# A change to a kernel

A Trainium2 kernel in raw Bass for eight cores. Each change is traced through the code before it is run; then its result is given, and at the end why.

## The inputs

From the reference program:

~~~python
kernel_name = 'mk_vit_tower_d1_tok_img4096_r4_a9e5e8'
~~~

The reference program's inputs, by name, type and shape, before any split over the cores:

~~~text
x: float32 [32, 64, 64, 2]
L0_tok_A_abslog: float32 [64, 64]
L0_tok_A_phase: float32 [64, 64]
L0_attn_Wq: float32 [1024, 4096]
L0_attn_Wk: float32 [1024, 1024]
L0_attn_Wv: float32 [1024, 1024]
L0_attn_Wo: float32 [4096, 1024]
L0_ffn_gate_w: float32 [8, 1024]
L0_ffn_base_w: float32 [1024, 1024]
L0_ffn_base_b: float32 [1024]
L0_ffn_lora_A: float32 [8, 16, 1024]
L0_ffn_lora_B: float32 [8, 1024, 16]
~~~

## The kernel

This version passes the check below. Parts that the changes do not touch are left out, as marked.

~~~python
from contextlib import ExitStack
import numpy as np
import concourse.bass as bass
from concourse import mybir
F32 = mybir.dt.float32
F16 = mybir.dt.float16
BF16 = mybir.dt.bfloat16
ALU = mybir.AluOpType
ACT = mybir.ActivationFunctionType
X = mybir.AxisListType.X
CORES = 8
P = 128
BATCH, POS, NST = 32, 64, 64
SEQS = BATCH // CORES
HID = 1024
HALF = HID // 2
TOK = SEQS * POS
TILES = TOK // P
KC = HID // P
HEADS, KVH, DH = 32, 8, 128
GRP = HEADS // KVH
H2 = GRP // 2
QW, KVW = GRP * DH, 2 * DH
GW = QW + KVW
STEPS = KVH * TILES
# ... lines 26 to 28 left out
PARTS = (F16, BF16)
SCORE = 1.0 / float(np.sqrt(DH))
# ... lines 31 to 35 left out
HH = P // NST
HJ = POS // HH
CHUNK = 8
CHUNKS = HJ // CHUNK
MC = COARSE + 1
MAGIC = 12582912.0
PI = float(np.pi)
PAIRS = KC // 2
AUX = ["ag"] + [("base", c) for c in range(KC)] + ["lb"]
AUX_PER_GROUP = 2
PIECES = []
for g in range(KVH):
    PIECES += [("w", g, i) for i in range(PAIRS)] + (AUX[(g - 2) * AUX_PER_GROUP:(g - 1) * AUX_PER_GROUP] if g > 1 else [])
SPLIT_BY = {a: k + 1 for k, a in enumerate(PIECES)}
POOLED = [a[0] != "w" or (a[1] > 1 and a[2] == PAIRS - 1) for a in PIECES]
STAGE = 6
SLOT = 2 * GW
WO_N = HEADS // 2
WO_RING = 6
WO_LAG = 4
WO_EARLY = 3
def wo_slot(m):
    return m % WO_EARLY if m < 3 * WO_EARLY else m % (2 * WO_EARLY)
def wo_before(m):
    return max((x for x in range(m) if wo_slot(x) == wo_slot(m)), default=None)
WO_AHEAD = 4
WO_TAIL = {(-1, "t"): [(0, 0, 0)], (0, "kvB"): [(0, 0, 1)], (0, "t"): [(0, 1, 0), (0, 1, 1)], (0, "s"): [(0, 2, 0), (0, 2, 1)],
           (0, "v"): [(0, 3, 0)], (1, "qa"): [(0, 3, 1)], (1, "pt"): [(1, 0, 0), (1, 0, 1)]}
WO_ORDER = []
for x in range(WO_AHEAD, WO_N + WO_LAG):
    WO_ORDER += ([(1, x - WO_LAG)] if x > WO_AHEAD else []) + ([(0, x)] if x < WO_N else [])
def constants():
    p = np.arange(P)
    pos = p % POS
    inv = (1.0 / (np.float32(10000.0) ** (2.0 * np.arange(DH // 2, dtype=np.float32) / np.float32(DH)))).astype(np.float32)
    fr = pos[:, None].astype(np.float32) * inv[None, :]
    causal = pos[:, None] >= np.arange(POS)[None, :]
    s, t = p[:, None], p[None, :]
    mid = POS // 2 - 1
    cum = ((s % POS <= t % POS) * 1.0 - (s % POS <= mid) * 1.0) * (s // POS == t // POS) / 16.0
    mult = [FINE * a for a in range(COARSE)] + [1] + list(range(FINE))
    return {
        "ident": np.eye(P, dtype=np.float32),
        "rope": (np.sqrt(SCORE) * np.concatenate([np.cos(fr), np.sin(fr), -np.sin(fr)], axis=1)).astype(np.float32),
        "masks": np.concatenate([np.where(causal, 0.0, -BIG), (pos[:, None] <= np.arange(POS)[None, :]) * 1.0], axis=1).astype(np.float32),
# ... lines 81 to 86 left out
class Region:
    def __init__(self, tensor, words):
        self.tensor, self.words, self.used = tensor, words, 0
    def take(self, *shape, dt=F32):
        n = int(np.prod(shape))
        w = n if dt == F32 else n // 2
        assert self.used + w <= self.words, (self.used, w, self.words)
        flat = self.tensor[:, self.used:self.used + w]
        self.used += w
        if dt != F32:
            flat = flat.bitcast(dt)
        names = "abcde"[:len(shape)]
        return flat.rearrange(f"p ({' '.join(names)}) -> p {' '.join(names)}", **dict(zip(names, shape)))
def positive(eng, sem, value):
    if value > 0:
        eng.wait_ge(sem, value)
def tokens_stage(nc, io, m):
    sem = m.sem
    params_in, mult_in, c_in = sem("params_in"), sem("mult_in"), sem("c_in")
    mult_kept, angles, rounds, coarse_turns, fine_turns = (sem("t_" + n) for n in
        ("mult_kept", "angles", "rounds", "coarse_turns", "fine_turns"))
    dec_arg, dec_done, mags, coarse_trig, fine_trig = (sem("t_" + n) for n in
        ("dec_arg", "dec_done", "mags", "coarse_trig", "fine_trig"))
    link, powers_done, pre_kept, coeffs, fine_re, fine_im, q3_ready, g_pool, g_re, g_im = (sem("t_" + n) for n in
        ("link", "powers_done", "pre_kept", "coeffs", "fine_re", "fine_im", "q3_ready", "g_pool", "g_re", "g_im"))
    h_done = sem("h_done")
    m.h_copied = [sem(f"h_copied{hh}") for hh in range(HH)]
    m.tokens_made = g_im
    A = Region(m.work, m.work_words)
    params, cs = A.take(2, HJ), A.take(2, HJ, SEQS)
    mult = A.take(MC + FINE)
    u, small = A.take(HJ), A.take(11, HJ)
    t1, c1, d1, s1 = (A.take(HJ, MC) for _ in range(4))
    pre = A.take(HJ, COARSE)
    c2, d2, s2 = (A.take(HJ, FINE) for _ in range(3))
    prod, cf = A.take(2, HJ, SEQS), A.take(2, HJ, SEQS)
    B = Region(m.base, m.base_words)
    gre, gim = (B.take(HJ, SEQS, COARSE) for _ in range(2))
    q1, q4 = (B.take(CHUNK, SEQS, COARSE) for _ in range(2))
    q3, t2 = B.take(CHUNK, SEQS, COARSE), B.take(HJ, FINE)
    own = lambda hh: slice(hh * NST, (hh + 1) * NST)
    pH = lambda q, hh: m.bank[2 * (q % 2) + hh][own(hh)].rearrange("p (j c a) -> p j c a", j=CHUNK, c=SEQS)
    multP = m.bank[3][:, 0:MC + FINE]
    CUT = HALF // MC
    coarse_cut = ((slice(0, CUT), m.bank[0]), (slice(CUT, HJ), m.bank[6]))
    fineP = [m.bank[i][:].rearrange("p (j n) -> p j n", j=CHUNK) for i in (1, 2, 4, 5)]
    preP, pimP = (m.bank[i][:].rearrange("p (j n) -> p j n", j=HJ) for i in (4, 5))
    cosP = lambda q: m.bank[6 + q % 2][:].rearrange("p (j n) -> p j n", j=CHUNK)
    q2P = lambda q: m.bank[6 + q % 2][:].rearrange("p (j c a) -> p j c a", j=CHUNK, c=SEQS)
# ... lines 136 to 145 left out
    def sync(sp):
        sp.dma_start(params.rearrange("p a j -> p (a j)"), io["params"]).then_inc(params_in, 16)
        sp.dma_start(cs.rearrange("p r j c -> p (r j c)"), io["x"]).then_inc(c_in, 16)
    def decays(pool):
# ... lines 150 to 154 left out
    def factors(pool, q):
        pool.wait_ge(coeffs, 2)
        pool.wait_ge(pre_kept, 1)
        positive(pool, g_im, q)
# ... lines 159 to 166 left out
    def tensor(pe):
        for q in range(CHUNKS):
# ... lines 169 to 172 left out
            for hh in range(HH):
                positive(pe, m.h_copied[hh], q - 1)
            for jj in range(CHUNK):
                j = q * CHUNK + jj
                for i, (w, e) in enumerate(((gre, c2), (gim, s2))):
                    for hh in range(HH):
                        last = nc.tensor.matmul(pH(q, hh)[:, jj].rearrange("p c a -> p (c a)"), e[own(hh), j, :],
                                                w[own(hh), j].rearrange("p c a -> p (c a)"), start=(i == 0), stop=(i == 1),
                                                skip_group_check=True)
            last.then_inc(h_done, 1)
    a = nc.scalar.activation
    def keep_multipliers(act):
        act.wait_ge(mult_in, 16)
        a(multP, mult, ACT.Copy).then_inc(mult_kept, 1)
    def round_coarse(act):
        act.wait_ge(angles, 1)
        for js, to in coarse_cut:
            n = (js.stop - js.start) * MC
            last = a(to[:, 0:n].rearrange("p (j n) -> p j n", n=MC), t1[:, js, :], ACT.Identity, bias=m.magic[:])
# ... lines 192 to 202 left out
    def trig_coarse(act):
        act.wait_ge(coarse_turns, 1)
        a(c1, t1, ACT.Abs).then_inc(mags, 1)
        a(s1, t1, ACT.Sin, scale=-2 * PI)
        act.wait_ge(mags, 1)
        a(c1, c1, ACT.Sin, bias=m.halfpi[:], scale=-2 * PI).then_inc(coarse_trig, 1)
    def trig_fine(act, q):
# ... lines 210 to 213 left out
        positive(act, g_re, q - 1)
        positive(act, g_im, q - 1)
        a(cosP(q), c2[:, chunk(q), :], ACT.Sin, bias=m.halfpi[:], scale=-2 * PI).then_inc(fine_trig, 1)
    def keep_powers(act):
        act.wait_ge(powers_done, 1)
        a(pre, preP, ACT.Copy).then_inc(pre_kept, 1)
    def copied(q, hh):
        return m.hT[own(hh)].rearrange("p a (c j) -> p j c a", c=SEQS)[:, chunk(q)], pH(q, hh)
    def copy(act, q, hh):
        act.wait_ge(h_done, q + 1)
        dst, src = copied(q, hh)
        a(dst, src, ACT.Copy).then_inc(m.h_copied[hh], 1)
    def copy_dve(dve, q, hh):
# ... lines 227 to 229 left out
        dst, src = copied(q, hh)
        nc.vector.tensor_copy(dst, src).then_inc(m.h_copied[hh], 1)
    def vector(dve):
# ... lines 233 to 243 left out
        def turn(q):
# ... lines 245 to 247 left out
            v.scalar_tensor_tensor(t, flat(fineP[q]), MAGIC, t, ALU.subtract, ALU.subtract).then_inc(fine_turns, 1)
        def turn_coarse():
            dve.wait_ge(angles, 1)
            dve.wait_ge(rounds, 1)
            for js, at in coarse_cut:
                t = flat(t1[:, js, :])
                last = v.scalar_tensor_tensor(t, at[:, 0:(js.stop - js.start) * MC], MAGIC, t, ALU.subtract, ALU.subtract)
            last.then_inc(coarse_turns, 1)
        def factor(q):
# ... lines 257 to 262 left out
            v.tensor_tensor(gre[:, chunk(q)], q1, q2P(q), ALU.subtract).then_inc(g_re, 1)
# ... lines 264 to 276 left out
        v.tensor_tensor(t1, by_coarse(u), coarse_of(multP), ALU.mult).then_inc(angles, 1)
# ... lines 278 to 295 left out
        after(done(v.tensor_scalar(ar, ar, 1.0, None, ALU.subtract)))
# ... lines 297 to 306 left out
        after(done(v.tensor_tensor(n3, n3, n4, ALU.subtract)))
# ... lines 308 to 316 left out
        v.tensor_tensor(cf[:, 0], cf[:, 0], prod[:, 0], ALU.subtract)
# ... lines 318 to 323 left out
    return dict(multipliers=multipliers, sync=sync, decays=decays, factors=factors, tensor=tensor, keep_multipliers=keep_multipliers,
                round_coarse=round_coarse, round_fine=round_fine, decay_coarse=decay_coarse, decay_fine=decay_fine,
                trig_coarse=trig_coarse, trig_fine=trig_fine, keep_powers=keep_powers, copy=copy, copy_dve=copy_dve, vector=vector)
def norm_stage(nc, io, m):
    sem = m.sem
    rows_done, stats, var_ready, sd_ready, rs_ready, shift_ready, x_t, x_hi, x_lo = (sem("n_" + n) for n in
        ("rows_done", "stats", "var_ready", "sd_ready", "rs_ready", "shift_ready", "x_t", "x_hi", "x_lo"))
    xn_ready = [sem(f"n_xn_ready{t}") for t in range(TILES)]
    kept_rows = [sem(f"kept{t}") for t in range(TILES)]
# ... lines 333 to 336 left out
    xn = B.take(TILES, HID)
# ... lines 338 to 340 left out
    R = [m.bank[4 + i] for i in range(4)]
    pX = [[m.bank[2 * t + j][:].rearrange("p (c n) -> p c n", c=4) for j in range(2)] for t in range(TILES)]
    half = lambda j: slice(j * HALF, (j + 1) * HALF)
    def rows(pe):
        for hh in range(HH):
            pe.wait_ge(m.h_copied[hh], CHUNKS)
        for a in range(COARSE):
            last = nc.tensor.transpose(R[a // TURNS][:, (a % TURNS) * P:(a % TURNS + 1) * P], m.hT[:, a, :], m.ident[:])
            if a % TURNS == TURNS - 1:
                last.then_inc(rows_done, 1)
# ... lines 351 to 354 left out
    def keep(act, t, i):
        act.wait_ge(rows_done, i + 1)
        dst, src = kept(t, i)
        nc.scalar.activation(dst, src, ACT.Copy).then_inc(kept_rows[t], 1)
# ... lines 359 to 372 left out
    def normalise(dve):
# ... lines 374 to 379 left out
        for j in range(2):
            v.tensor_scalar(xn[:, 0, half(j)], m.ht[:, 0, half(j)], mv[:, 0, 0:1], rs[:, 0, :], ALU.subtract, ALU.mult).then_inc(xn_ready[0], 1)
# ... lines 382 to 385 left out
    def transposes(pe):
        for j in range(2):
            for t in range(TILES):
                pe.wait_ge(xn_ready[t], j + 1)
                for c in range(4 * j, 4 * j + 4):
                    last = nc.tensor.transpose(pX[t][j][:, c % 4, :], xn[:, t, c * P:(c + 1) * P], m.ident[:])
# ... lines 392 to 396 left out
    def high(act, j):
        for t in range(TILES):
            act.wait_ge(x_t, TILES * j + t + 1)
            nc.scalar.activation(columns(m.xh, t, j), features(t, j), ACT.Copy).then_inc(x_hi, 1)
    def low(dve, j):
        for t in range(TILES):
            dve.wait_ge(x_hi, TILES * j + t + 1)
            nc.vector.tensor_tensor(columns(m.xl, t, j), features(t, j), columns(m.xh, t, j), ALU.subtract).then_inc(x_lo, 1)
    return dict(rows=rows, keep=keep, moments=moments, variances=variances, root=root,
                normalise=normalise, normalise_act=normalise_act, transposes=transposes,
                high=high, low=low)
def weights_stage(nc, io, m):
    sem = m.sem
    w_in = [sem(f"w_in{i}") for i in range(STAGE)]
    w_high, w_pool, w_vec = sem("w_high"), sem("w_pool"), sem("w_vec")
    ring = Region(m.stage, STAGE * SLOT).take(STAGE, SLOT)
    def parts(k):
        piece = PIECES[k]
        if piece[0] == "w":
            _, g, i = piece
            dst = [m.Wg[g % 2][x][:, 2 * i:2 * i + 2, :].rearrange("p k n -> p (k n)") for x in range(2)]
            src = io["wqkv"][g, :, 2 * i * GW:(2 * i + 2) * GW]
        elif piece[0] == "base":
            c = piece[1]
            dst, src = [m.BT[x][:, c, :] for x in range(2)], io["base"][c]
        elif piece == "ag":
            dst, src = [m.AG[x].rearrange("p k n -> p (k n)") for x in range(2)], io["ag"]
        else:
            dst, src = m.LB, io["lb"]
        return ring[:, k % STAGE, 0:src.shape[-1]], dst, src
    def split(eng, count):
        positive(eng, w_pool, sum(POOLED[:max(count, 0)]))
        positive(eng, w_vec, count - sum(POOLED[:max(count, 0)]))
    def load(eng, k):
        staged, _, src = parts(k)
        split(eng, k - STAGE + 1)
        eng.dma_start(staged, src).then_inc(w_in[k % STAGE], 16)
    def high(act, k):
        staged, dst, _ = parts(k)
        act.wait_ge(w_in[k % STAGE], 16 * (k // STAGE + 1))
        if PIECES[k][0] == "w":
            positive(act, m.q_done, (PIECES[k][1] - 1) * TILES)
        nc.scalar.activation(dst[0], staged, ACT.Copy).then_inc(w_high, 1)
    def low_pool(pool, k):
        staged, dst, _ = parts(k)
        pool.wait_ge(w_high, k + 1)
        nc.gpsimd.tensor_tensor(dst[1], staged, dst[0], ALU.subtract).then_inc(w_pool, 1)
    def low(dve, k):
        staged, dst, _ = parts(k)
        dve.wait_ge(w_high, k + 1)
        nc.vector.tensor_tensor(dst[1], staged, dst[0], ALU.subtract).then_inc(w_vec, 1)
    m.weights_split = split
    return dict(load=load, high=high, low=low, low_pool=low_pool)
def wo_weights_stage(nc, io, m):
    sem = m.sem
    wo_in = [sem(f"wo_in{i}") for i in range(2 * WO_EARLY)]
    wo_high, wo_low = sem("wo_high"), sem("wo_low")
    m.wo_used = sem("wo_used")
    N = 2 * HID
    D = Region(m.work, m.work_words)
    m.late = D.take(WO_EARLY, N)
    m.late_words = D.used
    early = Region(m.stage, STAGE * SLOT).take(WO_EARLY, N)
# ... lines 460 to 462 left out
    m.WoS = [[halves[i // per].take(N, dt=dt) for dt in PARTS] for i in range(WO_RING)]
    def low_done(eng, x):
        eng.wait_ge(wo_low, x + 1)
    def load(eng, x):
        slot, before = wo_slot(x), wo_before(x)
        if before is not None:
            low_done(eng, before)
        elif slot < WO_EARLY:
            m.weights_split(eng, len(PIECES))
        else:
            eng.wait_ge(m.o_copied, STEPS)
        turn = sum(wo_slot(y) == slot for y in range(x))
        eng.dma_start(slots[slot].rearrange("p (i n) -> p i n", i=2), io["wo"][x]).then_inc(wo_in[slot], 16)
    def high(act, x):
        slot = wo_slot(x)
        act.wait_ge(wo_in[slot], 16 * sum(wo_slot(y) == slot for y in range(x + 1)))
        if x < WO_RING:
            act.wait_ge(m.q_done, STEPS - TILES if x < per else STEPS)
        else:
            act.wait_ge(m.wo_used, x - WO_RING + 1)
        nc.scalar.activation(m.WoS[x % WO_RING][0], slots[slot], ACT.Copy).then_inc(wo_high, 1)
    def low(dve, x):
        slot, part = wo_slot(x), m.WoS[x % WO_RING]
        dve.wait_ge(wo_high, x + 1)
        nc.vector.tensor_tensor(part[1], slots[slot], part[0], ALU.subtract).then_inc(wo_low, 1)
    return dict(load=load, high=high, low=low, low_done=low_done)
def attention_stage(nc, io, m):
# ... lines 490 to 513 stand in the diff
    own = lambda b: slice(b * POS, (b + 1) * POS)
    kv_done, kv_copied, q_done = sem("kv_done"), sem("kv_copied"), sem("q_done")
    qmax_ready, q_read, qexp_done, q_roped, qrs_ready, q_decayed = (sem(n) for n in
        ("qmax_ready", "q_read", "qexp_done", "q_roped", "qrs_ready", "q_decayed"))
    kmax_ready, kexp_done, k_terms, k_roped, krs_ready, k_decayed = (sem(n) for n in
# ... lines 519 to 533 stand in the diff
                if lag is None:
                    if n // TILES < KVH:
                        fns[name](n // TILES)
# ... lines 537 to 542 stand in the diff
        pool.wait_ge(m.consts_in, 48)
        nc.gpsimd.tensor_copy(m.maskb[:], masks[:, 0, :]).then_inc(mask_ready, 1)
    def tensor(pe, beside):
        mm = nc.tensor.matmul
        def project(out, g, t, cols, chunks):
            tok = slice(t * P, (t + 1) * P)
            for c in chunks:
                wv = [m.Wg[g % 2][i][:, c, cols] for i in range(2)]
                mm(out, xh[:, c, tok], wv[0], start=(c == 0), stop=False, skip_group_check=True)
                mm(out, xh[:, c, tok], wv[1], start=False, stop=False, skip_group_check=True)
                last = mm(out, xl[:, c, tok], wv[0], start=False, stop=(c == KC - 1), skip_group_check=True)
            return last
        def kv(g, t, pieces=range(PAIRS)):
            positive(pe, kv_copied, g)
            for i in pieces:
# ... lines 558 to 561 left out
            if PAIRS - 1 in pieces:
# ... lines 563 to 565 left out
                kv(0, 0)
            kv(g, 1)
        def kv_first(g):
            if g + 1 < KVH:
                kv(g + 1, 0, range(PAIRS // 2))
        def kv_first_rest(g):
            if g + 1 < KVH:
# ... lines 573 to 590 stand in the diff
        def q(n, p, chunks):
            return project(QP[p][:], n // TILES, n % TILES, slice(0, QW), chunks)
        def q_first(n, p):
            if n >= 2:
                pe.wait_ge(q_read, n - 1)
                pe.wait_ge(qexp_done, n - 1)
            q(n, p, range(KC // 2))
# ... lines 598 to 603 left out
        def cumulate(g):
            pe.wait_ge(gate_ready, g + 1)
            positive(pe, eG_done, g)
            positive(pe, kt_copied, TILES * g)
            mm(G.rearrange("p t d -> p (t d)"), cum[:], gate[:].rearrange("p t d -> p (t d)"), start=True, stop=True,
               skip_group_check=True).then_inc(G_done, 1)
        def scores(n, p):
            if n == 0:
# ... lines 612 to 625 stand in the diff
            last.then_inc(sc_done, 1)
        def p_transpose(n, p):
            pe.wait_ge(p_ready, n + 1)
            for hp in range(H2):
                last = mm(LT[:, 2 * hp:2 * hp + 2, :].rearrange("p h t -> p (h t)"), PR[:, p, 2 * hp:2 * hp + 2, :].rearrange("p b t -> p (b t)"),
                          ident[:], start=False, stop=True, is_transpose=True, skip_group_check=True)
            last.then_inc(pt_done, 1)
        def values(n, p):
            pe.wait_ge(pt_copied, n + 1)
            positive(pe, o_copied, n)
            for b in range(2):
                mm(OP[b].rearrange("p h t -> p (h t)"), V[own(b), (n // TILES) % 2, n % TILES, :], PT[own(b), p, :],
                   start=True, stop=True, skip_group_check=True).then_inc(o_done, 1)
        pe.wait_ge(m.consts_in, 48)
        run([("kvB", None), ("qa", 0), ("q5", 0), ("t", 1), ("q6", 0), ("pt", 2), ("qc", 0), ("s", 1), ("G", None), ("v", 2)],
            [("qa", 0), ("q5", 0), ("q6", 0), ("qc", 0), ("t", 1), ("pt", 2), ("kvA", None), ("kvR", None), ("s", 1), ("v", 2)],
            {"kvA": kv_first, "kvR": kv_first_rest, "kvB": kv_second, "qa": q_first, "G": cumulate, "q5": q_fifth, "q6": q_sixth, "qc": q_last, "t": transposes,
             "s": scores, "pt": p_transpose, "v": values}, beside)
    def scalar(act, beside):
        a = nc.scalar.activation
        def q_exp(n, p):
            act.wait_ge(q_done, n + 1)
            act.wait_ge(qmax_ready, n + 1)
            positive(act, q_decayed, n - 1)
            for h in range(GRP):
                last = a(E[:, p, h, :], QP[p][:, h * DH:(h + 1) * DH], ACT.Exp, bias=qnb[:, p, h:h + 1],
                         accum_out=qsum[:, p, h:h + 1])
            last.then_inc(qexp_done, 1)
        def s_exp(n, p):
            act.wait_ge(smax_ready, n + 1)
            positive(act, p_ready, n - 1)
            for j in range(4):
                last = a(Es[:, p, j, :], SC[:, j, :], ACT.Exp, bias=snb[:, p, j:j + 1], accum_out=ssum[:, p, j:j + 1])
            last.then_inc(sexp_done, 1)
        def kv_copy(g):
            act.wait_ge(kv_done, TILES * (g + 1))
            if g >= 2:
                act.wait_ge(k_roped, g - 1)
                act.wait_ge(gate_ready, g - 1)
                act.wait_ge(o_done, 2 * TILES * (g - 1))
            a(KV[:, g % 2], KVP, ACT.Copy).then_inc(kv_copied, 1)
        def gates(g):
            act.wait_ge(kv_copied, g + 1)
            positive(act, gate_ready, g)
# ... lines 670 to 673 left out
            a(kx, kx, ACT.Ln, bias=1.0).then_inc(kln_done, 1)
        def k_exp(g):
            act.wait_ge(kmax_ready, g + 1)
            positive(act, k_decayed, g)
            for t in range(TILES):
                last = a(Ek[:, t, :], K[:, g % 2, t, :], ACT.Exp, bias=knb[:, t:t + 1], accum_out=ksum[:, t:t + 1])
            last.then_inc(kexp_done, 1)
# ... lines 681 to 691 stand in the diff
            positive(act, k_decayed, g)
            a(eG[:, g % 2], G, ACT.Exp)
            a(eGn, G, ACT.Exp, scale=-1.0).then_inc(eG_done, 1)
        def o_copy(n, p):
            act.wait_ge(o_done, 2 * (n + 1))
            g, t = n // TILES, n % TILES
            for b in range(2):
# ... lines 699 to 707 stand in the diff
            for _ in range(len(dims) - len(table.shape)):
                table = table.unsqueeze(1)
            return table.broadcast_to(dims)
        cos, sines = rope[:, 0, :], rope[:, 1:3, :]
        def q_max(n, p):
            dve.wait_ge(q_done, n + 1)
            positive(dve, qexp_done, n - 1)
            v.tensor_reduce(qnb[:, p, :], QP[p][:].rearrange("p (h d) -> p h d", h=GRP), X, ALU.max, negate=True).then_inc(qmax_ready, 1)
        def q_rope(n, p):
            q4 = QP[p][:].rearrange("p (h x d) -> p h x d", h=GRP, x=2)
# ... lines 718 to 728 stand in the diff
            dve.wait_ge(qexp_done, n + 1)
            dve.wait_ge(eG_done, g + 1)
            v.reciprocal(qrs[:, p, :], qsum[:, p, :]).then_inc(qrs_ready, 1)
            dve.wait_ge(qrs_ready, n + 1)
            positive(dve, t_done, n - 1)
            for h in range(GRP):
                last = v.scalar_tensor_tensor(QD[:, p, h, :], E[:, p, h, :], qrs[:, p, h:h + 1], eG[:, g % 2, t, :], ALU.mult, ALU.mult)
            last.then_inc(q_decayed, 1)
        def s_max(n, p):
            dve.wait_ge(sc_done, n + 1)
            positive(dve, sexp_done, n - 1)
            v.tensor_reduce(snb[:, p, :], SC, X, ALU.max, negate=True).then_inc(smax_ready, 1)
        def s_prob(n, p):
# ... lines 742 to 744 left out
            positive(dve, pt_done, n - 1)
            v.tensor_tensor(PR[:, p], Es[:, p], srs[:, p, :].unsqueeze(2).broadcast_to([P, 4, POS]), ALU.mult).then_inc(p_ready, 1)
        def k_rope(g):
            Kg = K[:, g % 2]
            k4 = Kg.rearrange("p t (x d) -> p t x d", x=2)
            dims = [P, TILES, 2, DH // 2]
            dve.wait_ge(kv_copied, g + 1)
# ... lines 752 to 772 stand in the diff
            v.reciprocal(krs, ksum).then_inc(krs_ready, 1)
            dve.wait_ge(krs_ready, g + 1)
            positive(dve, t_done, TILES * (g - 1))
            for t in range(TILES):
                last = v.scalar_tensor_tensor(KD[:, g % 2, t, :], Ek[:, t, :], krs[:, t:t + 1], eGn[:, t, :], ALU.mult, ALU.mult)
            last.then_inc(k_decayed, 1)
        def pt_mask(n, p):
            dve.wait_ge(pt_done, n + 1)
            positive(dve, o_done, 2 * (n - 1))
# ... lines 782 to 791 stand in the diff
    D.used = m.late_words
    xn, lw = D.take(TILES, HID), D.take(TILES, NE, RANK)
    x2h, x2l = D.take(TILES, KC, P, dt=F16), D.take(TILES, KC, P, dt=F16)
    lwh, lwl = D.take(TILES, P, dt=F16), D.take(TILES, P, dt=F16)
    st, mv, sd, rs = D.take(TILES, 2, 6), D.take(TILES, 2), D.take(TILES, 1), D.take(TILES, 1)
    carry = D.take(1)
    lg, ew, sel, rank, wf = (D.take(TILES, NE) for _ in range(5))
    gt, eq = D.take(TILES, NE, NE), D.take(TILES, NE, NE)
    top, ntop, wsum, wr = (D.take(TILES, 1) for _ in range(4))
    Y = [[bank[0], bank[1]], [bank[3], bank[2]]]
    XT = [bank[i][:].rearrange("p (c n) -> p c n", c=4) for i in (5, 6)]
    F = [[bank[7], bank[4]], [bank[3], bank[2]]]
    LG, LWT = bank[0], bank[1]
    y_done = [sem(f"y_done{t}") for t in range(TILES)]
    h2_ready, stats, var_ready, sd_ready, rs_ready, xn_ready, hb_ready = (sem("o_" + n) for n in
        ("h2_ready", "stats", "var_ready", "sd_ready", "rs_ready", "xn_ready", "hb_ready"))
    x_t, x_hi, x_lo, lg_done, top_ready, ew_ready, lw_ready, lw_t, lw_hi, lw_lo, f_done, fin_ready, out_done = (sem("o_" + n) for n in
        ("x_t", "x_hi", "x_lo", "lg_done", "top_ready", "ew_ready", "lw_ready", "lw_t", "lw_hi", "lw_lo", "f_done", "fin_ready", "out_done"))
    link, link2 = sem("o_link"), sem("o_link2")
    cols = lambda y: slice(y * HALF, (y + 1) * HALF)
    def project(pe, t, x, ys=(0, 1)):
        for y in ys:
            if x == 0:
                if t == 0:
# ... lines 816 to 823 stand in the diff
            for i in range(2):
                head = 2 * x + i
                for part in range(2):
                    w = m.WoS[x % WO_RING][part][:, i * HID + y * HALF:i * HID + (y + 1) * HALF]
                    last = nc.tensor.matmul(Y[t][y][:], m.oT[:, t, head, :], w, start=(head == 0 and part == 0),
                                            stop=(head == HEADS - 1 and part == 1))
        if x == WO_N - 1:
# ... lines 831 to 833 left out
    def x_transpose(pe, t):
        pe.wait_ge(xn_ready, t + 1)
        if t == 0:
            pe.wait_ge(m.pt_copied, STEPS)
            pe.wait_ge(m.kt_copied, STEPS)
        positive(pe, x_lo, t)
        for c in range(KC):
            last = nc.tensor.transpose(XT[c // 4][:, c % 4, :], xn[:, t, c * P:(c + 1) * P], m.ident[:])
        last.then_inc(x_t, 1)
    def gates(pe, t):
        pe.wait_ge(x_lo, t + 1)
        pe.wait_ge(h2_ready, t + 1)
        positive(pe, lw_ready, t)
# ... lines 847 to 852 left out
    def base(pe, t, y):
        mm = nc.tensor.matmul
        if t == 0:
            pe.wait_ge(m.o_copied, STEPS)
            m.weights_split(pe, len(PIECES))
        for c in range(KC):
            mm(F[t][y][:], x2h[:, t, c, :], m.BT[0][:, c, cols(y)], start=(c == 0), stop=False)
            mm(F[t][y][:], x2h[:, t, c, :], m.BT[1][:, c, cols(y)], start=False, stop=False)
            mm(F[t][y][:], x2l[:, t, c, :], m.BT[0][:, c, cols(y)], start=False, stop=False)
    def lw_transpose(pe, t):
        pe.wait_ge(lw_ready, t + 1)
        positive(pe, lw_lo, t)
        nc.tensor.transpose(LWT[:, 0:P], lw[:, t].rearrange("p e r -> p (e r)"), m.ident[:]).then_inc(lw_t, 1)
# ... lines 866 to 874 left out
    def high(act, t):
        act.wait_ge(x_t, t + 1)
        for j in range(2):
            nc.scalar.activation(x2h[:, t, 4 * j:4 * j + 4, :], XT[j], ACT.Copy).then_inc(x_hi, 1)
# ... lines 879 to 881 left out
    def lw_high(act, t):
        act.wait_ge(lw_t, t + 1)
        nc.scalar.activation(lwh[:, t, :], LWT[:, 0:P], ACT.Copy).then_inc(lw_hi, 1)
# ... lines 885 to 897 left out
    def normalise(dve, t):
# ... lines 899 to 902 left out
        v.tensor_scalar(xn[:, t, :], m.ht[:, t, :], mv[:, t, 0:1], rs[:, t, :], ALU.subtract, ALU.mult).then_inc(xn_ready, 1)
# ... lines 904 to 906 left out
    def low(dve, t):
        for j in range(2):
            dve.wait_ge(x_hi, 2 * t + j + 1)
            last = v.tensor_tensor(x2l[:, t, 4 * j:4 * j + 4, :], XT[j], x2h[:, t, 4 * j:4 * j + 4, :], ALU.subtract)
        last.then_inc(x_lo, 1)
    def gating(dve, t):
        dve.wait_ge(lg_done, t + 1)
        count = [6 * t]
        def step(ins):
# ... lines 916 to 919 left out
        step(v.tensor_copy(l, LG[:, ER:AGW]))
# ... lines 921 to 923 left out
        step(v.tensor_tensor(eq[:, t], other, me, ALU.is_equal))
        v.tensor_scalar(ntop[:, t, :], top[:, t, :], -1.0, None, ALU.mult).then_inc(top_ready, 1)
        step(v.tensor_tensor(eq[:, t], eq[:, t], m.before[:], ALU.mult))
        step(v.tensor_tensor(gt[:, t], gt[:, t], eq[:, t], ALU.add))
        step(v.tensor_reduce(rank[:, t, :], gt[:, t], X, ALU.add))
        step(v.tensor_scalar(sel[:, t, :], rank[:, t, :], 1.5, None, ALU.is_lt))
    def weights(dve, t):
        dve.wait_ge(ew_ready, t + 1)
        count = [4 * t]
        def step(ins):
# ... lines 934 to 936 left out
        step(v.tensor_tensor(ew[:, t, :], ew[:, t, :], sel[:, t, :], ALU.mult))
        step(v.tensor_reduce(wsum[:, t, :], ew[:, t, :], X, ALU.add))
        step(v.reciprocal(wr[:, t, :], wsum[:, t, :]))
        step(v.tensor_scalar(wf[:, t, :], ew[:, t, :], wr[:, t, :], LORA_SCALE, ALU.mult, ALU.mult))
        v.tensor_tensor(lw[:, t], LG[:, 0:ER].rearrange("p (e r) -> p e r", e=NE), wf[:, t, :].unsqueeze(2).broadcast_to([P, NE, RANK]),
                        ALU.mult).then_inc(lw_ready, 1)
    def lw_low(dve, t):
        dve.wait_ge(lw_hi, t + 1)
        v.tensor_tensor(lwl[:, t, :], LWT[:, 0:P], lwh[:, t, :], ALU.subtract).then_inc(lw_lo, 1)
# ... lines 946 to 957 left out
    return dict(project=project, x_transpose=x_transpose, gates=gates, base=base, lw_transpose=lw_transpose, lora=lora,
# ... lines 959 to 961 left out
def build(nc, io):
    with ExitStack() as ctx:
        m = Names()
        m.sb = lambda name, shape, dt=F32: ctx.enter_context(nc.sbuf_tensor(name, shape, dt))
        m.sem = lambda name: ctx.enter_context(nc.semaphore(name))
        m.work_words, m.base_words = 11264, KC * HID
        m.work, m.base = m.sb("work", [P, m.work_words]), m.sb("base_parts", [P, m.base_words])
        m.stage = m.sb("stage", [P, STAGE * SLOT])
        m.Wg_words = [m.sb(f"group{i}", [P, KC * GW]) for i in range(2)]
        m.oT_words = m.sb("oT", [P, TILES * HEADS * P // 2])
        m.Wg = [[r.take(KC, GW, dt=dt) for dt in PARTS] for r in (Region(w, KC * GW) for w in m.Wg_words)]
        base = Region(m.base, m.base_words)
        m.BT = [base.take(KC, HID, dt=dt) for dt in PARTS]
        m.hT = Region(m.oT_words, COARSE * SEQS * HJ).take(COARSE, SEQS * HJ)
        m.oT = m.oT_words[:].bitcast(BF16).rearrange("p (t h n) -> p t h n", t=TILES, h=HEADS)
        m.ht = m.sb("h_rows", [P, TILES, HID])
        m.xh, m.xl = m.sb("x_high", [P, KC, TOK], F16), m.sb("x_low", [P, KC, TOK], F16)
        m.AG = [m.sb(f"ag_part{i}", [P, KC, AGW], dt)[:] for i, dt in enumerate(PARTS)]
        m.LB = [m.sb(f"lb_part{i}", [P, HID], dt)[:] for i, dt in enumerate(PARTS)]
        m.ident, m.rope, m.masks = m.sb("ident", [P, P]), m.sb("rope", [P, 3, DH // 2]), m.sb("masks", [P, 2, POS])
        m.identb, m.maskb = m.sb("ident_bf16", [P, P], BF16), m.sb("mask_bf16", [P, POS], BF16)
        m.cum, m.before, m.bias = m.sb("cum", [P, P]), m.sb("before", [P, NE, NE]), m.sb("bias", [P, HID])
        m.eps, m.halfpi, m.magic = m.sb("eps", [P, 1]), m.sb("halfpi", [P, 1]), m.sb("magic", [P, 1])
        m.bank = [ctx.enter_context(nc.psum_tensor(f"bank{i}", [P, HALF], F32)) for i in range(8)]
        m.consts_in, m.ident_in, late_in, small = m.sem("consts_in"), m.sem("ident_in"), m.sem("late_in"), m.sem("small")
        tok = tokens_stage(nc, io, m)
        norm = norm_stage(nc, io, m)
        m.q_done = None
        wts = weights_stage(nc, io, m)
# ... lines 991 to 1004 stand in the diff
        @block.sync
        def _(sp):
            tok["sync"](sp)
            sp.dma_start(m.ident[:], io["ident"]).then_inc(m.ident_in, 16)
            for k in range(PAIRS):
                wts["load"](sp, k)
            sp.dma_start(m.rope[:].rearrange("p a b -> p (a b)"), io["rope"]).then_inc(m.consts_in, 16)
            sp.dma_start(m.masks[:].rearrange("p a b -> p (a b)"), io["masks"]).then_inc(m.consts_in, 16)
# ... lines 1013 to 1020 stand in the diff
                out["store"](sp, t)
            out["stored"](sp)
        @block.gpsimd
        def _(pool):
            tok["decays"](pool)
            for q in range(CHUNKS):
                tok["factors"](pool, q)
            att["constants_low"](pool)
            for n, k in aside:
                pool.wait_ge(m.q_done, n + 1)
                wts["low_pool"](pool, k)
# ... lines 1032 to 1035 left out
        def _(pe):
            tok["tensor"](pe)
            pe.wait_ge(m.ident_in, 16)
            norm["rows"](pe)
            norm["transposes"](pe)
            def between(n, name):
                for t, x, y in WO_TAIL.get((n - STEPS, name), []):
                    out["project"](pe, t, x, (y,))
            att["tensor"](pe, between)
            for t, x in WO_ORDER:
                if (t, x) == (1, WO_N - 1):
                    out["x_transpose"](pe, 0)
                out["project"](pe, t, x)
            out["gates"](pe, 0)
# ... lines 1050 to 1054 left out
            out["gates"](pe, 1)
# ... lines 1056 to 1060 left out
        def _(act):
# ... lines 1062 to 1077 left out
            for q in range(CHUNKS):
# ... lines 1079 to 1081 left out
                wts["high"](act, q)
# ... lines 1083 to 1090 left out
            def between(n, name):
                for k in highs.get((n, name), []):
                    wts["high"](act, k)
                for x in wo_highs.get((n, name), []):
                    wo["high"](act, x)
            for i in range(PAIRS):
                wts["high"](act, SPLIT_BY[("w", 1, i)] - 1)
            att["scalar"](act, between)
            for x in range(WO_RING, WO_N):
                wo["high"](act, x)
# ... lines 1101 to 1110 left out
        def _(dve):
# ... lines 1112 to 1115 left out
            wts["low"](dve, 0)
            for q in range(CHUNKS // 2, CHUNKS):
                tok["copy_dve"](dve, q, 1)
            wts["low"](dve, 1)
# ... lines 1120 to 1124 left out
            for j in range(2):
                norm["low"](dve, j)
                wts["low"](dve, PAIRS // 2 + j)
            def between(n, name):
                for k in lows.get((n, name), []):
                    wts["low"](dve, k)
                for x in wo_lows.get((n, name), []):
                    wo["low"](dve, x)
            for i in range(PAIRS):
                wts["low"](dve, SPLIT_BY[("w", 1, i)] - 1)
            att["vector"](dve, between)
            for x in range(WO_RING, WO_N):
                wo["low"](dve, x)
# ... lines 1138 to 1152 left out
def kernel(x, L0_tok_A_abslog, L0_tok_A_phase, L0_attn_Wq, L0_attn_Wk, L0_attn_Wv, L0_attn_Wo, L0_ffn_gate_w, L0_ffn_base_w,
# ... lines 1154 to 1157 left out
    rows = lambda w, n: w.reshape(-1, P, n)
# ... lines 1159 to 1163 left out
    shared = {
        "wqkv": wqkv,
        "wo": np.asarray(L0_attn_Wo).reshape(WO_N, 2, P, HID).transpose(0, 2, 1, 3),
        "base": rows(np.asarray(L0_ffn_base_w).T, HID),
# ... lines 1168 to 1176 left out
    io = {k: nc.dram_tensor(f"in_{k}", a.shape, mybir.dt.from_np(a.dtype), kind="ExternalInput").ap() for k, a in maps[0].items()}
    io["out"] = nc.dram_tensor("out_rows", (TOK, HID), F32, kind="ExternalOutput").ap()
# ... lines 1179 to 1181 left out
    rows = np.concatenate([done.results[i]["out_rows"].reshape(1, HH, SEQS, HJ, HID) for i in range(CORES)], axis=0)
    return rows.transpose(0, 2, 1, 3, 4).reshape(BATCH, POS, HID)
~~~

## The check

Each version is built for the chip and then run in the instruction-level simulator with its race detector on. The run must end, and the outputs must be finite and agree with the reference within bounds. A version can fail by a data race, a semaphore race, a deadlock, NaN or inf, wrong values, a read of memory that it has not written, or a refusal by the build. The simulator fills memory that was never written with NaN and refuses most reads of bytes that still belong to an earlier tile.

## Change 1, to the kernel above

~~~diff
--- before.py
+++ after.py
@@ -490,24 +490,25 @@
     sem, bank = m.sem, m.bank
     ident, rope, masks, cum, xh, xl = m.ident, m.rope, m.masks, m.cum, m.xh, m.xl
     W = Region(m.work, m.work_words)
+    QRS, QT = W.take(2, GRP, DH, dt=F16), W.take(2, 2, GRP, POS, dt=F16)
+    KRS, KRT = W.take(2, TILES, DH, dt=F16), W.take(2, 2, TILES, P, dt=F16)
     KV = W.take(2, TILES, KVW)
     K, V = KV[:, :, :, 0:DH], KV[:, :, :, DH:KVW]
     kx, gate, Ek, eGn = (W.take(TILES, DH) for _ in range(4))
-    eG, KR, KD = (W.take(2, TILES, DH) for _ in range(3))
+    eG, KD = (W.take(2, TILES, DH) for _ in range(2))
     kt1, kt2 = (W.take(TILES, 2, DH // 2) for _ in range(2))
     qnb, qsum, qrs = (W.take(2, GRP) for _ in range(3))
     knb, ksum, krs = (W.take(TILES) for _ in range(3))
     snb, ssum, srs = (W.take(2, 4) for _ in range(3))
-    E, QR, QD = (W.take(2, GRP, DH) for _ in range(3))
+    E, QD = (W.take(2, GRP, DH) for _ in range(2))
     t1, t2 = (W.take(GRP, 2, DH // 2) for _ in range(2))
-    QT, ET = W.take(2, 2, GRP, POS, dt=F16), W.take(2, GRP, POS)
-    KRT, KDT = W.take(2, P, dt=F16), W.take(P)
+    KDT, ET = W.take(P), W.take(2, GRP, POS)
     Es, PR = (W.take(2, 4, POS) for _ in range(2))
     PT = W.take(2, H2 * P)
     QP, KVP = bank[0:2], bank[2][:].rearrange("p (t d) -> p t d", t=TILES)
-    TQ, TE = (bank[i][:].rearrange("p (h d) -> p h d", h=GRP) for i in (3, 4))
+    TE = bank[3][:].rearrange("p (h d) -> p h d", h=GRP)
     KG = bank[5][:].rearrange("p (i d) -> p i d", i=4)
-    G, KRP, KDP = KG[:, 0:TILES, :], KG[:, TILES, :], KG[:, TILES + 1, :]
+    G, KDP = KG[:, 0:TILES, :], KG[:, TILES, :]
     SC = bank[6][:, 0:4 * POS].rearrange("p (j t) -> p j t", j=4)
     LT = bank[6][:, 4 * POS:].rearrange("p (h t) -> p h t", h=GRP)
     OP = [bank[i][:, 0:GRP * POS].rearrange("p (h t) -> p h t", h=GRP) for i in (7, 4)]
@@ -519,15 +520,15 @@
         ("kmax_ready", "kexp_done", "k_terms", "k_roped", "krs_ready", "k_decayed"))
     kabs_done, knegexp_done, kln_done, gate_ready, G_done, eG_done = (sem(n) for n in
         ("kabs_done", "knegexp_done", "kln_done", "gate_ready", "G_done", "eG_done"))
-    t_done, kt_done, qt_copied, kt_high, kt_copied, qt_low = (sem(n) for n in
-        ("t_done", "kt_done", "qt_copied", "kt_high", "kt_copied", "qt_low"))
+    t_done, kt_done, qt_copied, kt_copied = (sem(n) for n in ("t_done", "kt_done", "qt_copied", "kt_copied"))
+    qr_high, qr_low, qt_in, kr_high, kr_low, kt_in = (sem(n) for n in ("qr_high", "qr_low", "qt_in", "kr_high", "kr_low", "kt_in"))
     sc_done, smax_ready, sexp_done, srs_ready, p_ready = (sem(n) for n in
         ("sc_done", "smax_ready", "sexp_done", "srs_ready", "p_ready"))
     pt_done, pt_copied, o_done, o_copied = (sem(n) for n in ("pt_done", "pt_copied", "o_done", "o_copied"))
     mask_ready = sem("mask_ready")
     m.kv_copied, m.q_done, m.o_copied, m.q_read, m.qexp_done, m.qt_copied = (
         kv_copied, q_done, o_copied, q_read, qexp_done, qt_copied)
-    m.kt_copied, m.pt_copied, m.qt_low = kt_copied, pt_copied, qt_low
+    m.kt_copied, m.pt_copied = kt_copied, pt_copied
     def run(even, odd, fns, beside):
         for n in range(STEPS + 3):
             for name, lag in (odd if n % 2 else even):
@@ -537,6 +538,16 @@
                 elif 0 <= n - lag < STEPS:
                     fns[name](n - lag, (n - lag) % 2)
                 beside(n, name)
+    def turned(sp, n):
+        g = n // TILES
+        if n % TILES == 0:
+            sp.wait_ge(kr_low, g + 1)
+            positive(sp, sc_done, TILES * (g - 1))
+            sp.dma_start(KRT[:, g % 2].rearrange("p x t n -> p (x t) n"), KRS.rearrange("p x t d -> p (x t d)"), transpose=True).then_inc(kt_in, 16)
+        sp.wait_ge(qr_low, n + 1)
+        positive(sp, sc_done, n)
+        for b in range(2):
+            sp.dma_start(QT[:, b].rearrange("p x h n -> p (x h) n"), QRS[own(b)].rearrange("p x h d -> p (x h d)"), transpose=True).then_inc(qt_in, 16)
     def constants_low(pool):
         pool.wait_ge(m.ident_in, 16)
         nc.gpsimd.tensor_copy(m.identb[:], ident[:]).then_inc(mask_ready, 1)
@@ -573,18 +584,11 @@
                 kv(g + 1, 0, range(PAIRS // 2, PAIRS))
         def transposes(n, p):
             g, t = n // TILES, n % TILES
-            pe.wait_ge(q_roped, n + 1)
             pe.wait_ge(q_decayed, n + 1)
-            pe.wait_ge(k_roped, g + 1)
             pe.wait_ge(k_decayed, g + 1)
-            positive(pe, qt_copied, 2 * n)
+            positive(pe, qt_copied, n)
             positive(pe, kt_copied, n)
-            positive(pe, qt_low, n)
-            positive(pe, o_copied, n - 1)
-            nc.tensor.transpose(KRP, KR[:, g % 2, t, :], ident[:])
             nc.tensor.transpose(KDP, KD[:, g % 2, t, :], ident[:]).then_inc(kt_done, 1)
-            for h in range(GRP):
-                nc.tensor.transpose(TQ[:, h, :], QR[:, p, h, :], ident[:])
             for h in range(GRP):
                 last = nc.tensor.transpose(TE[:, h, :], QD[:, p, h, :], ident[:])
             last.then_inc(t_done, 1)
@@ -612,14 +616,15 @@
                 pe.wait_ge(mask_ready, 2)
             positive(pe, pt_copied, n)
             mm(SC, m.identb[:], m.maskb[:].unsqueeze(1).broadcast_to([P, 4, POS]), start=True, stop=False, skip_group_check=True)
-            pe.wait_ge(qt_copied, 2 * (n + 1))
-            pe.wait_ge(qt_low, n + 1)
-            pe.wait_ge(kt_copied, n + 1)
+            pe.wait_ge(qt_in, 32 * (n + 1))
+            pe.wait_ge(kt_in, 16 * (n // TILES + 1))
             for hp in range(H2):
                 for b in range(2):
-                    rows = lambda x: QT[:, x, b, 2 * hp:2 * hp + 2, :].rearrange("p h t -> p (h t)")
+                    rows = lambda x: QT[:, b, x, 2 * hp:2 * hp + 2, :].rearrange("p h t -> p (h t)")
                     for i, (x, y) in enumerate(((0, 0), (0, 1), (1, 0))):
-                        mm(SC[:, 2 * hp + b, :], rows(x), KRT[:, y, own(b)], start=False, stop=(i == 2), skip_group_check=True)
+                        mm(SC[:, 2 * hp + b, :], rows(x), KRT[:, (n // TILES) % 2, y, n % TILES, own(b)], start=False, stop=(i == 2), skip_group_check=True)
+            pe.wait_ge(qt_copied, n + 1)
+            pe.wait_ge(kt_copied, n + 1)
             for b in range(2):
                 last = mm(LT[own(b)].rearrange("p h t -> p (h t)"), KDT[:, own(b)], ET[:, b].rearrange("p h t -> p (h t)"),
                           start=True, stop=True, skip_group_check=True)
@@ -681,11 +686,17 @@
         def t_copy(n, p):
             act.wait_ge(kt_done, n + 1)
             positive(act, sc_done, n)
-            a(KRT[:, 0, :], KRP, ACT.Copy)
-            a(KDT, KDP, ACT.Copy).then_inc(kt_high, 1)
+            a(KDT, KDP, ACT.Copy).then_inc(kt_copied, 1)
             act.wait_ge(t_done, n + 1)
-            for src, dst in ((TQ, QT[:, 0]), (TE, ET)):
-                a(dst.rearrange("p b h t -> p h b t"), src[:].rearrange("p h (b t) -> p h b t", b=2), ACT.Copy).then_inc(qt_copied, 1)
+            a(ET.rearrange("p b h t -> p h b t"), TE[:].rearrange("p h (b t) -> p h b t", b=2), ACT.Copy).then_inc(qt_copied, 1)
+        def q_high(n, p):
+            act.wait_ge(q_roped, n + 1)
+            positive(act, qt_in, 32 * n)
+            a(QRS[:, 0].rearrange("p h d -> p (h d)"), t1[:].rearrange("p h x d -> p (h x d)"), ACT.Copy).then_inc(qr_high, 1)
+        def k_high(g):
+            act.wait_ge(k_roped, g + 1)
+            positive(act, kt_in, 16 * g)
+            a(KRS[:, 0].rearrange("p t d -> p (t d)"), kt1[:].rearrange("p t x d -> p (t x d)"), ACT.Copy).then_inc(kr_high, 1)
         def decays(g):
             act.wait_ge(G_done, g + 1)
             positive(act, q_decayed, TILES * (g - 1))
@@ -699,9 +710,9 @@
                 dst = m.oT[:, :, g * GRP:(g + 1) * GRP, (2 * t + b) * HJ:(2 * t + b + 1) * HJ]
                 last = a(dst, OP[b].rearrange("p h (x j) -> p x h j", x=HH), ACT.Copy, scale=0.5)
             last.then_inc(o_copied, 1)
-        run([("kvc", None), ("kg", None), ("tc", 1), ("ke", None), ("qe", 0), ("d", None), ("o", 2), ("se", 1)],
-            [("tc", 1), ("qe", 0), ("o", 2), ("se", 1)],
-            {"kvc": kv_copy, "kg": gates, "ke": k_exp, "d": decays, "qe": q_exp, "tc": t_copy, "se": s_exp, "o": o_copy}, beside)
+        run([("kvc", None), ("kg", None), ("tc", 1), ("kh", None), ("ke", None), ("qe", 0), ("d", None), ("o", 2), ("se", 1), ("qh", 0)],
+            [("tc", 1), ("qe", 0), ("o", 2), ("se", 1), ("qh", 0)],
+            {"kh": k_high, "qh": q_high, "kvc": kv_copy, "kg": gates, "ke": k_exp, "d": decays, "qe": q_exp, "tc": t_copy, "se": s_exp, "o": o_copy}, beside)
     def vector(dve, beside):
         v = nc.vector
         def rope_tab(table, dims):
@@ -718,11 +729,11 @@
             dims = [P, GRP, 2, DH // 2]
             dve.wait_ge(qexp_done, n + 1)
             positive(dve, q_roped, n)
+            positive(dve, qr_low, n)
             v.tensor_tensor(t1[:], q4, rope_tab(cos, dims), ALU.mult)
             v.tensor_tensor(t2[:, :, ::-1, :], q4, rope_tab(sines, dims), ALU.mult).then_inc(q_read, 1)
             dve.wait_ge(q_read, n + 1)
-            positive(dve, t_done, n - 1)
-            v.tensor_tensor(QR[:, p].rearrange("p h d -> p (h d)"), t1[:].rearrange("p h x d -> p (h x d)"),
+            v.tensor_tensor(t1[:].rearrange("p h x d -> p (h x d)"), t1[:].rearrange("p h x d -> p (h x d)"),
                             t2[:].rearrange("p h x d -> p (h x d)"), ALU.add).then_inc(q_roped, 1)
         def q_decay(n, p):
             g, t = n // TILES, n % TILES
@@ -752,21 +763,23 @@
             positive(dve, kexp_done, g)
             v.tensor_reduce(knb, Kg, X, ALU.max, negate=True).then_inc(kmax_ready, 1)
             positive(dve, k_roped, g)
+            positive(dve, kr_low, g)
             v.tensor_tensor(kt1[:], k4, rope_tab(cos, dims), ALU.mult)
             v.tensor_tensor(kt2[:, :, ::-1, :], k4, rope_tab(sines, dims), ALU.mult).then_inc(k_terms, 1)
             dve.wait_ge(k_terms, g + 1)
-            positive(dve, t_done, TILES * (g - 1))
-            v.tensor_tensor(KR[:, g % 2].rearrange("p t d -> p (t d)"), kt1[:].rearrange("p t x d -> p (t x d)"),
+            v.tensor_tensor(kt1[:].rearrange("p t x d -> p (t x d)"), kt1[:].rearrange("p t x d -> p (t x d)"),
                             kt2[:].rearrange("p t x d -> p (t x d)"), ALU.add).then_inc(k_roped, 1)
             dve.wait_ge(kln_done, g + 1)
             positive(dve, G_done, g)
             v.scalar_tensor_tensor(gate, Kg, 0.0, kx, ALU.min, ALU.subtract).then_inc(gate_ready, 1)
-        def t_low(n, p):
-            dve.wait_ge(kt_high, n + 1)
-            v.tensor_tensor(KRT[:, 1, :], KRP, KRT[:, 0, :], ALU.subtract).then_inc(kt_copied, 1)
-            dve.wait_ge(qt_copied, 2 * n + 1)
-            v.tensor_tensor(QT[:, 1].rearrange("p b h t -> p h b t"), TQ[:].rearrange("p h (b t) -> p h b t", b=2),
-                            QT[:, 0].rearrange("p b h t -> p h b t"), ALU.subtract).then_inc(qt_low, 1)
+        def q_low(n, p):
+            dve.wait_ge(qr_high, n + 1)
+            v.tensor_tensor(QRS[:, 1].rearrange("p h d -> p (h d)"), t1[:].rearrange("p h x d -> p (h x d)"),
+                            QRS[:, 0].rearrange("p h d -> p (h d)"), ALU.subtract).then_inc(qr_low, 1)
+        def k_low(g):
+            dve.wait_ge(kr_high, g + 1)
+            v.tensor_tensor(KRS[:, 1].rearrange("p t d -> p (t d)"), kt1[:].rearrange("p t x d -> p (t x d)"),
+                            KRS[:, 0].rearrange("p t d -> p (t d)"), ALU.subtract).then_inc(kr_low, 1)
         def k_decay(g):
             dve.wait_ge(kexp_done, g + 1)
             dve.wait_ge(eG_done, g + 1)
@@ -782,10 +795,10 @@
             v.scalar_tensor_tensor(PT[:, p, :].rearrange("p (h t) -> p h t", h=GRP), LT, BIG,
                                    masks[:, 1, :].unsqueeze(1).broadcast_to([P, GRP, POS]), ALU.min, ALU.mult).then_inc(pt_copied, 1)
         dve.wait_ge(m.consts_in, 48)
-        run([("kr", None), ("ptm", 2), ("tl", 1), ("qm", 0), ("sm", 1), ("qr", 0), ("kd", None), ("qd", 0), ("sp", 1)],
-            [("qm", 0), ("ptm", 2), ("tl", 1), ("qr", 0), ("qd", 0), ("sm", 1), ("sp", 1)],
-            {"kr": k_rope, "kd": k_decay, "qm": q_max, "qr": q_rope, "qd": q_decay, "sm": s_max, "sp": s_prob, "ptm": pt_mask, "tl": t_low}, beside)
-    return dict(tensor=tensor, scalar=scalar, vector=vector, constants_low=constants_low)
+        run([("kr", None), ("ptm", 2), ("qm", 0), ("sm", 1), ("kl", None), ("qr", 0), ("kd", None), ("qd", 0), ("sp", 1), ("ql", 0)],
+            [("qm", 0), ("ptm", 2), ("qr", 0), ("qd", 0), ("sm", 1), ("ql", 0), ("sp", 1)],
+            {"kl": k_low, "ql": q_low, "kr": k_rope, "kd": k_decay, "qm": q_max, "qr": q_rope, "qd": q_decay, "sm": s_max, "sp": s_prob, "ptm": pt_mask}, beside)
+    return dict(tensor=tensor, scalar=scalar, vector=vector, constants_low=constants_low, turned=turned)
 def output_stage(nc, io, m, wo):
     sem, bank = m.sem, m.bank
     D = Region(m.work, m.work_words)
@@ -816,8 +829,7 @@
                     pe.wait_ge(m.q_read, STEPS - 1 + y)
                     pe.wait_ge(m.qexp_done, STEPS - 1 + y)
                 else:
-                    pe.wait_ge(m.qt_copied, 2 * STEPS)
-                    pe.wait_ge(m.qt_low, STEPS)
+                    pe.wait_ge(m.qt_copied, STEPS)
                     pe.wait_ge(m.kv_copied, KVH)
             pe.wait_ge(m.o_copied, ((2 * x + 1) // GRP + 1) * TILES)
             wo["low_done"](pe, x)
@@ -991,14 +1003,16 @@
         att = attention_stage(nc, io, m)
         wo = wo_weights_stage(nc, io, m)
         out = output_stage(nc, io, m, wo)
-        highs, lows, aside = {}, {}, []
+        highs, lows, aside, loads = {}, {}, [], {}
         for g in range(2, KVH):
             n = (g - 1) * TILES
             w = [SPLIT_BY[("w", g, i)] - 1 for i in range(PAIRS)]
             aux = [k for k in range(w[-1] + 1, w[-1] + 1 + AUX_PER_GROUP) if k < len(PIECES) and PIECES[k][0] != "w"]
-            highs.update({(n - 1, "o"): w[:1], (n - 1, "se"): w[1:2], (n, "se"): w[2:], (n + 1, "qe"): aux})
+            highs.update({(n - 1, "o"): w[:1], (n - 1, "se"): w[1:2], (n, "qh"): w[2:], (n + 1, "qh"): aux})
             lows.update({(n - 1, "sm"): w[:1], (n, "kr"): w[1:2], (n, "sp"): w[2:3]})
             aside += [(n + 1, w[3])] + [(n + 2, k) for k in aux]
+            for step, pieces in ((n - 1, w[:2]), (n, w[2:3]), (n + 1, w[3:]), (n + 2, aux)):
+                loads.setdefault(step, []).extend(k + STAGE for k in pieces if k + STAGE < len(PIECES))
         wo_highs = {(STEPS - 2, "kg"): [0], (STEPS - 2, "se"): [1], (STEPS - 1, "tc"): [2], (STEPS - 1, "se"): [3], (STEPS, "tc"): [4], (STEPS, "se"): [5]}
         wo_lows = {(STEPS - 2, "kr"): [0], (STEPS - 1, "qd"): [1], (STEPS - 1, "sp"): [2], (STEPS, "sm"): [3], (STEPS + 1, "ptm"): [4, 5]}
         block = ctx.enter_context(nc.Block())
@@ -1013,8 +1027,12 @@
             sp.dma_start(m.cum[:], io["cum"]).then_inc(m.consts_in, 16)
             sp.dma_start(m.before[:].rearrange("p a b -> p (a b)"), io["before"]).then_inc(late_in, 16)
             sp.dma_start(m.bias[:], io["base_b"].rearrange("(a n) -> a n", a=1).broadcast_to([P, HID])).then_inc(late_in, 16)
-            for k in range(PAIRS, len(PIECES)):
+            for k in range(PAIRS, 2 * PAIRS + STAGE):
                 wts["load"](sp, k)
+            for n in range(STEPS):
+                att["turned"](sp, n)
+                for k in loads.get(n, []):
+                    wts["load"](sp, k)
             for x in range(WO_N):
                 wo["load"](sp, x)
             for t in range(TILES):
~~~

### Trace

1. The diff, in order.
 - Buffers: adds QRS, KRS (F16 stagings), swaps the first two indices of QT and reshapes KRT. Drops QR, KR, the PSUM views TQ (bank 4) and KRP (bank 5); KDP moves one slot down in bank 5.
 - Semaphores: drops kt_high, qt_low; adds qr_high, qr_low, qt_in, kr_high, kr_low, kt_in.
 - `turned` issues DMA transposes on SP.
 - PE `transposes` loses the Q and K rope transposes; `scores` waits qt_in, kt_in.
 - ACT: `t_copy` shrinks; `q_high` and `k_high` are added ("qh", "kh").
 - DVE: rope adds in place in t1, kt1; `t_low` goes; `q_low` and `k_low` come.
 - Output `project` waits qt_copied at STEPS.
 - Schedule: highs keys move to "qh"; a `loads` dict; SP interleaves `turned`, weight loads, then the wo loads.

2. Space. GRP=4, TILES=2, STEPS=16. New words: QRS 512, QT 512, KRS 256, KRT 512, KV 1024, four gate buffers 1024, eG+KD 1024, kt1+kt2 512, small 24+6+24, E+QD 2048, t1+t2 1024, KDT+ET 640, Es+PR 1024, PT 512. The sum is 10654, plus nothing else, against 11264. It fits.

3. Are the transposes legal? `QRS[own(b)]` is [64, 1024] F16 into QT[:, b], [128, 8, 64]; KRS is [128, 512] into [128, 4, 128]. The Trainium skill's DMA page asks for HWDGE, 2-byte dtype, partitions a multiple of 16, an SBUF destination and 32-byte alignment. Offsets 0, 2048, 4096 and 5120 bytes, and 1024-byte halves, meet that. All come from SP alone, so there is a single transposing stream. Closed.

4. Is the data layout right? QRS columns run (x h d); block (x,h) transposed gives partition d, column the token, so QT[:, b, x, h, t]. `scores` reads `QT[:, b, x, 2*hp:2*hp+2, :]`. KRT[:, g%2, x, t, n] is read as `KRT[:, (n // TILES) % 2, y, n % TILES, own(b)]`. These agree.

5. Orders round the new buffers.
 - QRS: `q_high` waits qt_in 32n, so step n-1's two DMAs have read it. The full 32 is only met by both, since turned(n) waits qr_low n+1, which follows that wait. No increments of two steps mix.
 - t1: `positive(dve, qr_low, n)` follows qr_high n, so ACT has read it. The in-place add waits q_read.
 - QT: rewritten after sc_done n. KRT slot g%2: after sc_done 2(g-1), the last read of group g-2.
 - kt1, KRS: kr_low g and kt_in 16g guard them.
 - ET, KDT: t_copy waits sc_done n. TE and KDP: transposes wait qt_copied n and kt_copied n.
 Closed.

6. Bank 4 had TQ and now has only OP[1] in the loop, so the dropped `positive(pe, o_copied, n - 1)` in transposes guarded only TQ. `values` keeps its own o_copied wait. Closed.

7. Weight loads. SP first loads pieces 0..13. Group 2 has w = 8..11, aux 12, 13; group 3 has w = 14..17, aux 18, 19. loads: step 1 → 14, 15; step 2 → 16; step 3 → 17, 20, 21; step 4 → 18, 19, 22. Load 20 waits for splits 0..14, with 12 and 13 done by Pool after q_done 5. Can q_done 5 come while SP sits before turned(4)? PE step 4 runs qa(4), t(3), pt(2), qc(4) before s(3); none of those needs turned(4). No stall is seen there.

8. Order of the high parts. In step 3 ACT runs "o" → piece 14, "se" → piece 15, then "qh" → 12, 13. w_high therefore reaches 13 by piece 14, 14 by 15, 15 by 12 and 16 by 13. Pool's `pool.wait_ge(w_high, k + 1)` for k=12 asks 13 and for k=13 asks 14, both met by other pieces. Does q_done 5 order them anyway? DVE at (3,"sm") does low(14), waiting w_high 15, so piece 12 is done before p_ready 3, pt(2) and qc(4). Piece 13 needs w_high 16, first waited by DVE at (4,"kr"), and no printed line puts that before q_done 5 (q_fifth and q_sixth are left out). So Pool's read of BT[0] for piece 13 is not ordered after ACT's write by the printed waits. In time, ACT performs 13 straight after 12, while PE still has DVE's q_low and s_prob, then pt(2) and the last projection ahead; stale bytes are unlikely. This is a possible race.

9. The wo loads. SP now does all of `for n in range(STEPS): att["turned"](sp, n)` before `wo["load"](sp, x)`. Does any consumer need wo earlier? The unchanged line says `wo_highs = {(STEPS - 2, "kg"): [0], ...`. So ACT, after "kg" in step 14, calls wo high(0), which does `act.wait_ge(wo_in[slot], 16 * ...)`: wo_in[0] ≥ 16.
 Only SP's wo load 0 supplies that; the loop there covers every x in WO_N once, and `loads` holds only k < len(PIECES).

10. Follow SP. To reach wo load 0 it must pass turned(14) with g=7: `sp.wait_ge(kr_low, 8)`. The eighth kr_low comes from DVE k_low(7), "kl" at step 14, which waits kr_high 8. That comes from ACT k_high(7), "kh" at step 14. The ACT even list is kvc, kg, tc, kh, ...: "kh" stands after "kg". Since `beside(n, name)` runs right after each name, ACT is held before "kh".
 The cycle is ACT (14,"kg") → wo_in[0] → SP turned(14) → kr_low 8 → DVE k_low(7) → kr_high 8 → ACT "kh". DVE is held even earlier: `(STEPS - 2, "kr"): [0]` runs wo low(0), waiting wo_high 1. In the earlier form SP went from the weight loads straight to wo load 0, which waited only for the splits, so the early slot was harmless.

11. Could hidden lines break the cycle? They would have to load wo 0 from another queue, which would double SP's own load. The printed SP block has no earlier load.

12. Weighing. The wait cycle at step 14 holds on every schedule. The unordered read of piece 13 comes earlier in time, but its data is very probably in place and whether it is reported depends on how the detector credits w_high. The forecast is that the run gets to step 14, where ACT, DVE and SP wait on each other for ever.

Verdict before the run: it deadlocks (chance of passing: 2 in 100).

### Result

The version failed with a data race.

~~~text
RaceCondition: Single-core race (core 0)
READ(base_parts) without proper synchronization with prior op WRITE(base_parts) which is Activation instruction #126, but this READ is only synchronized with Activation instructions through #125.
Prior Instruction I-2948 : ACT Activation wait:S[w_in1]>=48 out=[dt.float16@base_parts_set:[[16384, 128], [1, 1024]]] in=[dt.float32@stage_set+1536:[[9216, 128], [1, 1024]], 0, 1, 0] func=ActivationFunctionType.Copy  update:S[w_high]++1
Current Instruction I-346 :  PL TensorTensor wait:S[w_high]>=14 out=[dt.bfloat16@base_parts_set+8192:[[16384, 128], [1, 1024]]] in=[dt.float32@stage_set+1536:[[9216, 128], [1, 1024]], dt.float16@base_parts_set:[[16384, 128], [1, 1024]]] op=AluOpType.subtract  update:S[w_pool]++1
~~~

## Trying a fix

Step 8 found this race: the unsynchronized write is ACT #126, `w_in1` >= 48, the high part of piece 13, and the Pool's read, whose `w_high` >= 14 piece 15 meets, is synchronized only through #125. The changed line gives `aux` the key (n + 1, "qh"), behind 14 and 15. The repair can restore rising piece order; the old key "qe" does. Step 10's wait cycle is mended too, with wo loads 0 to 3 issued inside SP's loop.

~~~diff
--- before.py
+++ after.py
@@ -1009,5 +1009,5 @@
             w = [SPLIT_BY[("w", g, i)] - 1 for i in range(PAIRS)]
             aux = [k for k in range(w[-1] + 1, w[-1] + 1 + AUX_PER_GROUP) if k < len(PIECES) and PIECES[k][0] != "w"]
-            highs.update({(n - 1, "o"): w[:1], (n - 1, "se"): w[1:2], (n, "qh"): w[2:], (n + 1, "qh"): aux})
+            highs.update({(n - 1, "o"): w[:1], (n - 1, "se"): w[1:2], (n, "qh"): w[2:], (n + 1, "qe"): aux})
             lows.update({(n - 1, "sm"): w[:1], (n, "kr"): w[1:2], (n, "sp"): w[2:3]})
             aside += [(n + 1, w[3])] + [(n + 2, k) for k in aux]
@@ -1034,5 +1034,7 @@
                 for k in loads.get(n, []):
                     wts["load"](sp, k)
-            for x in range(WO_N):
+                for x in {STEPS - 3: range(WO_EARLY), STEPS - 2: range(WO_EARLY, WO_EARLY + 1)}.get(n, ()):
+                    wo["load"](sp, x)
+            for x in range(WO_EARLY + 1, WO_N):
                 wo["load"](sp, x)
             for t in range(TILES):
~~~

ACT now splits 12, 13, 14, 15 in order, so `w_high` >= 14 covers piece 13. Loads 0 to 2 after turned(13) need q_done 14 at most; load 3 after turned(14) needs low(0) at (14, "kr") and precedes turned(15), whose `q_high` stands behind high(3). Pieces 18 and 19 are loaded after turned(4), before (5, "qe"). No new cycle shows. The remaining risk is the transposed layout or a late overlap in `work` that the first fault hid. Chance of passing: 77 in 100.

The patched version passed the check.

The run confirms that the two hunks together pass the check; the patched version was not run on a chip. Neither hunk was tested alone, so the cycle of step 10 is argued from the code and not proven. The order hunk cures the race without any added wait. Restoring the order is one repair and not the only one: in the order of change 1, a Pool wait for count 16, which piece 13 makes, would also cover the read. It gives up the later place of `aux`, which again stands ahead of "o" and "se", and SP may now wait for the last splits before `turned(14)`.

## Why change 1 failed

`pool.wait_ge(w_high, k + 1)` means "piece k is converted" only if ACT converts in index order, a rule that comes from the code. Before change 1, `(n + 1, "qe"): aux` preceded "o" and "se" and kept that order. A chip could be harmed: the Trainium skill's architecture page says engines synchronise only through semaphores, so a late ACT write would let Pool subtract stale bytes. How likely that is was not run.

The trace in hindsight. Step 8 found the very pair and counts, then discounted them: "stale bytes are unlikely". That weighs timing, while the detector asks only for order; step 12 weighed timing again and left the report open, though step 8's own counts show that the Pool's wait does not cover piece 13. Step 12 then ranked a wait cycle at step 14 above the race, although the run meets the race around step 4.

The cycle of steps 9 and 10 follows from the printed lines, but the failing run stopped before it. The patched version does not have it: wo load 0 is issued after `turned` of step 13, and load 3, after `turned` of step 14, waits only for the low part of wo 0, which DVE does at `(STEPS - 2, "kr")`.

Step 2's total is wrong: its own terms add up to 10678 words, not 10654. It still fits in 11264.

Steps 1 and 6 also name the wrong view for bank 4. The removed line `for i in (3, 4)` put TQ in bank 3 and TE in bank 4, so the dropped `positive(pe, o_copied, n - 1)` guarded TE against OP[1]. Dropping it is still sound, because the change moves TE to bank 3.

To carry over. When a change moves producers to other points of a schedule and consumers wait on one shared counter by piece index, recount which piece makes each count. An unordered pair found this way is a race finding however unlikely the timing, and it ranks by when the run meets it.
